# First version of the two-adapter-layer kernel: on-chip planning, grouped weight passes, then base plus low-rank layer, in hand-synchronised Bass

A Trainium2 kernel in raw Bass, reviewed for correctness before it was run.

## The reference

~~~python
import numpy as np
import jax
import jax.numpy as jnp
def _softmax(x, axis=-1):
    return jax.nn.softmax(x, axis=axis)
def _gelu(x):
    return jax.nn.gelu(x, approximate=True)
def _silu(x):
    return jax.nn.silu(x)
def _sigmoid(x):
    return jax.nn.sigmoid(x)
def _layernorm(x, axis=-1, eps=1e-05):
    m = jnp.mean(x, axis=axis, keepdims=True)
    v = jnp.var(x, axis=axis, keepdims=True)
    return (x - m) / jnp.sqrt(v + eps)
def _scatter_add(tgt, idx, src, axis=0):
    return tgt.at[idx].add(src)
def _segment_sum(src, seg, n):
    return jax.ops.segment_sum(src, seg, n)
kernel_name = 'mk_cond_resid_d2_seqx_r8_b74d69'
def setup_inputs(seed: int=0):
    np.random.seed(seed)
    _w = jnp.asarray
    def _rec_inputs():
        import jax
        import jax.numpy as jnp
        _rk = jax.random.key(seed)
        x = -7.109e-05 + 0.9999 * jax.random.normal(jax.random.fold_in(_rk, 1), (64, 32, 512), jnp.float32)
        _lenS = 32 - jax.random.randint(jax.random.fold_in(_rk, 7), (64,), 0, max(1, 32 // 4) + 1, jnp.int32)
        _lenS2 = 32 - jax.random.randint(jax.random.fold_in(_rk, 8), (64,), 0, max(1, 32 // 4) + 1, jnp.int32)
        itok_B_0_15 = jax.random.randint(jax.random.fold_in(_rk, 11), (64,), 0, 16, jnp.int32)
        itok_B_0_23 = jax.random.randint(jax.random.fold_in(_rk, 12), (64,), 0, 24, jnp.int32)
        return (x, itok_B_0_15, itok_B_0_23)
    x, itok_B_0_15, itok_B_0_23 = _rec_inputs()
    def _L0_cond_setup():
        import jax, jax.numpy as jnp
        import numpy as np
        MAX_LORAS = 16
        IN, OUT = (512, 512)
        B, S = (8, 256)
        key = jax.random.key(seed)
        k1, k2, k3 = jax.random.split(key, 3)
        x = jax.random.normal(k1, (B, S, IN), dtype=jnp.float32)
        adapter_ids = jax.random.randint(k2, (B,), 0, MAX_LORAS)
        weight = jax.random.normal(k3, (MAX_LORAS, OUT, IN), dtype=jnp.float32) * 0.02
        return {'x': x, 'adapter_ids': adapter_ids, 'weight': weight}
    _L0_cond_all = _L0_cond_setup()
    _L0_cond_in = {k: v for k, v in _L0_cond_all.items() if k in ('weight',)}
    del _L0_cond_all
    def _L1_cond_setup():
        import jax, jax.numpy as jnp
        import numpy as np
        R = 16
        ALPHA = 32
        SCALING = ALPHA / R
        SLOTS = 32
        IN_F = 512
        OUT_F = 512
        B, T = (8, 128)
        key = jax.random.key(seed)
        k1, k2, k3, k4, k5, k6 = jax.random.split(key, 6)
        x = jax.random.normal(k1, (B, T, IN_F), dtype=jnp.float32)
        adapter_mapping = jax.random.randint(k2, (B,), 0, SLOTS, dtype=jnp.int32)
        W = jax.random.normal(k3, (OUT_F, IN_F), dtype=jnp.float32) * 0.02
        b = jax.random.normal(k4, (OUT_F,), dtype=jnp.float32) * 0.02
        lora_As = jax.random.normal(k5, (SLOTS, IN_F, R), dtype=jnp.float32) * 0.02
        lora_Bs = jax.random.normal(k6, (SLOTS, R, OUT_F), dtype=jnp.float32) * 0.02
        return {'x': x, 'adapter_mapping': adapter_mapping, 'W': W, 'b': b, 'lora_As': lora_As, 'lora_Bs': lora_Bs}
    _L1_cond_all = _L1_cond_setup()
    _L1_cond_in = {k: v for k, v in _L1_cond_all.items() if k in ('W', 'b', 'lora_As', 'lora_Bs')}
    del _L1_cond_all
    return {'x': x, 'itok_B_0_15': itok_B_0_15, 'itok_B_0_23': itok_B_0_23, 'L0_cond_weight': _L0_cond_in['weight'], 'L1_cond_W': _L1_cond_in['W'], 'L1_cond_b': _L1_cond_in['b'], 'L1_cond_lora_As': _L1_cond_in['lora_As'], 'L1_cond_lora_Bs': _L1_cond_in['lora_Bs']}
def reference(x, itok_B_0_15, itok_B_0_23, L0_cond_weight, L1_cond_W, L1_cond_b, L1_cond_lora_As, L1_cond_lora_Bs):
    import jax
    import jax.numpy as jnp
    def _L0_cond_ref(x, adapter_ids, weight):
        import jax, jax.numpy as jnp
        import numpy as np
        MAX_LORAS = 16
        IN, OUT = (512, 512)
        B, S = (8, 256)
        w = weight[adapter_ids]
        return jnp.einsum('bsi,boi->bso', x, w)
    def _L1_cond_ref(x, adapter_mapping, W, b, lora_As, lora_Bs):
        import jax, jax.numpy as jnp
        import numpy as np
        R = 16
        ALPHA = 32
        SCALING = ALPHA / R
        SLOTS = 32
        IN_F = 512
        OUT_F = 512
        B, T = (8, 128)
        base_out = jnp.einsum('bti,oi->bto', x, W) + b
        A = lora_As[adapter_mapping]
        Bm = lora_Bs[adapter_mapping]
        lora_h = jnp.einsum('bti,bir->btr', x, A)
        lora_out = jnp.einsum('btr,bro->bto', lora_h, Bm)
        return base_out + lora_out * SCALING
    x = x + _L0_cond_ref(x, itok_B_0_15, L0_cond_weight)
    x = x + _L1_cond_ref(x, itok_B_0_23, L1_cond_W, L1_cond_b, L1_cond_lora_As, L1_cond_lora_Bs)
    return x
_drawn_inputs = setup_inputs
def setup_inputs(seed=0):
    import zlib
    import numpy as np
    out = dict(_drawn_inputs(seed))
    spreads = {}
    factors = {'L1_cond_b': 3.658}
    for name, (base, spread) in spreads.items():
        noise = np.random.default_rng([zlib.crc32(name.encode()), seed]).standard_normal(out[name].shape)
        drawn = base * np.exp(spread * noise) if base else spread * noise
        out[name] = jnp.asarray(drawn.astype(out[name].dtype))
    for name, factor in factors.items():
        out[name] = (out[name] * factor).astype(out[name].dtype)
    return out
~~~

## The kernel

A first version; none has passed the check yet.

The kernel sorts the 64 samples by their first-layer adapter on the chip and packs up to four samples of one adapter into a 128-token unit, so each unit loads one 512x512 weight. It stores the result transposed in `x1T` in sorted order, then runs the base layer with its residual folded into the diagonal of W, plus a masked low-rank product for eight samples at a time. Matmuls run on float32r high and low parts (three products) to keep float32 accuracy. Run-time loops with absolute semaphore counts pipeline the five engines, and indirect DMAs gather the inputs and scatter the outputs.

~~~python
import concourse.bass as bass
from concourse import mybir
from contextlib import ExitStack
B, T, D = 64, 32, 512
NA, SLOTS, R = 16, 32, 16
SCALING = 2.0
P = 128
C = D // P
G = P // T
MAXU = NA + (B - NA) // G
TABU = MAXU + 2
NSLOT = G * TABU
TILES = B // G
PAIRS = TILES // 2
NW = 4
RANKS = B + G
LT, IOTA, K4, B32, P32, P16, ODD, EVEN, ONE, MASK, IDENT = 0, 64, 192, 208, 240, 241, 242, 243, 244, 308, 564
NCONST = IDENT + P
PLAN_ONEHOT, PLAN_ALL = 3, 19
T_ADAPTER, T_RANK, T_COUNT = 0, 32, 64
def two_adapter_layers(nc, x, meta, weights, w1, bias, lora_a, lora_b, consts, out):
    f32, f32r, i32 = mybir.dt.float32, mybir.dt.float32r, mybir.dt.int32
    ALU, ACT, AX = mybir.AluOpType, mybir.ActivationFunctionType, mybir.AxisListType
    ctx = ExitStack()
    with ctx:
        def sb(name, shape, dt=f32):
            return ctx.enter_context(nc.sbuf_tensor(name, shape, dt))
        def bank(name):
            return ctx.enter_context(nc.psum_tensor(name, [P, 512], f32))
        def sem(name):
            return ctx.enter_context(nc.semaphore(name))
        cst = sb("cst", [P, NCONST])
        ident = cst[:, IDENT:IDENT + P]
        mt = sb("mt", [B, 66], i32)
        mf = sb("mf", [B, 66])
        same = sb("same", [B, B])
        within = sb("within", [B, 1])
        onehot = sb("onehot", [B, NA])
        below = sb("below", [B, NA])
        count = sb("count", [B, NA])
        fours = sb("fours", [B, NA, NA])
        units_of = sb("units_of", [B, NA])
        prod = sb("prod", [B, 2, NA])
        before = sb("before", [B, 2])
        n_units = sb("n_units", [B, 1])
        slot_rank = sb("slot_rank", [B, 2])
        rank_m = sb("rank_m", [B, 1])
        place = sb("place", [B, NSLOT + B])
        m16 = sb("m16", [B, 32])
        table = sb("table", [1, 96], i32)
        rows = sb("rows", [P, TABU + TILES], i32)
        odd_part = sb("odd_part", [P, PAIRS])
        even_part = sb("even_part", [P, PAIRS])
        lora_rows = sb("lora_rows", [P, PAIRS], i32)
        w_raw = sb("w_raw", [P, NW, C, D])
        w_hi = sb("w_hi", [P, 2, C, D], f32r)
        w_lo = sb("w_lo", [P, 2, C, D], f32r)
        w1_raw = sb("w1_raw", [P, C, D])
        w1_hi = sb("w1_hi", [P, C, D], f32r)
        w1_lo = sb("w1_lo", [P, C, D], f32r)
        x_tok = sb("x_tok", [P, 4, D])
        xT_hi = sb("xT_hi", [P, 2, D], f32r)
        xT_lo = sb("xT_lo", [P, 2, D], f32r)
        y_tok = sb("y_tok", [P, 2, D])
        x1T = sb("x1T", [P, C, RANKS * T])
        x1_hi = sb("x1_hi", [P, 2, C, 2 * P], f32r)
        x1_lo = sb("x1_lo", [P, 2, C, 2 * P], f32r)
        a_raw = sb("a_raw", [P, 2, D])
        b_raw = sb("b_raw", [P, 2, D])
        a_hi = sb("a_hi", [P, D], f32r)
        a_lo = sb("a_lo", [P, D], f32r)
        b_hi = sb("b_hi", [P, D], f32r)
        b_lo = sb("b_lo", [P, D], f32r)
        h_own = sb("h_own", [P, 2 * P])
        h_hi = sb("h_hi", [P, 2 * P], f32r)
        h_lo = sb("h_lo", [P, 2 * P], f32r)
        bias_sb = sb("bias_sb", [P, D])
        o_tok = sb("o_tok", [P, 4, D])
        Y = [bank("Y0"), bank("Y1")]
        YT = [bank("YT0"), bank("YT1")]
        XT = [bank("XT0"), bank("XT1")]
        Hb = bank("Hb")
        S = bank("S")
        counts_ps = S[0:B, 0:NA]
        table_ps = S[0:1, 32:32 + 96]
        rows_ps = S[:, 128:128 + TABU + TILES]
        lora_ps = Hb[:, 0:2 * PAIRS]
        s_cst, s_meta, s_w1, s_bias = sem("s_cst"), sem("s_meta"), sem("s_w1"), sem("s_bias")
        w_in = [sem(f"w_in{k}") for k in range(NW)]
        x_in = [sem(f"x_in{k}") for k in range(4)]
        a_in = [sem(f"a_in{k}") for k in range(2)]
        b_in = [sem(f"b_in{k}") for k in range(2)]
        o_out = [sem(f"o_out{k}") for k in range(4)]
        s_plan = sem("s_plan")
        counts_ready = sem("counts_ready")
        tables_ps_ready = sem("tables_ps_ready")
        table_ready = sem("table_ready")
        lora_rows_ready = sem("lora_rows_ready")
        x_turned, x_hi_ready, x_lo_ready = sem("x_turned"), sem("x_hi_ready"), sem("x_lo_ready")
        w_hi_ready = sem("w_hi_ready")
        w_loA_ready, w_loB_ready = sem("w_loA_ready"), sem("w_loB_ready")
        mm_done, y_ready, y_turned, x1_ready = sem("mm_done"), sem("y_ready"), sem("y_turned"), sem("x1_ready")
        w1_diag, w1_hi_ready, w1_lo_ready = sem("w1_diag"), sem("w1_hi_ready"), sem("w1_lo_ready")
        x1_hi_ready, x1_lo_ready = sem("x1_hi_ready"), sem("x1_lo_ready")
        a_turned, a_hi_ready, a_lo_ready = sem("a_turned"), sem("a_hi_ready"), sem("a_lo_ready")
        b_hi_ready, b_lo_ready = sem("b_hi_ready"), sem("b_lo_ready")
        h_done, h_own_ready, h_hi_ready, h_lo_ready = sem("h_done"), sem("h_own_ready"), sem("h_hi_ready"), sem("h_lo_ready")
        tile_done = sem("tile_done")
        o_ready = [sem("o_ready0"), sem("o_ready1")]
        row_at = sb("row_at", [P, 4], i32)
        lora_at = sb("lora_at", [P, 2], i32)
        out_at = sb("out_at", [P, 4], i32)
        block = ctx.enter_context(nc.Block())
        def all_units(eng, unit):
            n = eng.value_load(table[0:1, T_COUNT:T_COUNT + 1], min_val=NA, max_val=MAXU)
            ran = eng.alloc_register(f"ran_{eng.engine.name}")
            last_k = eng.alloc_register(f"last_k_{eng.engine.name}")
            unit(0, 0)
            unit(1, 1)
            with eng.Fori(2, n, 4) as v:
                unit(v, 2)
                unit(v + 1, 3)
                eng.reg_mov(ran, v + 2)
                eng.reg_mov(last_k, 2)
                with eng.If(v + 2 < n):
                    unit(v + 2, 0)
                    unit(v + 3, 1)
                    eng.reg_mov(ran, v + 4)
                    eng.reg_mov(last_k, 0)
            return eng.snap(ran, min_val=NA, max_val=MAXU), eng.snap(last_k, min_val=0, max_val=2)
        def all_pairs(eng, pair):
            with eng.Fori(0, PAIRS // 2 - 1) as half:
                g = 2 * half
                pair(g, 0, False)
                pair(g + 1, 1, False)
            pair(PAIRS - 2, 0, False)
            pair(PAIRS - 1, 1, True)
        @block.sync
        def _(sp):
            sp.dma_start(mt[:, :], meta).then_inc(s_meta, 16)
            sp.dma_start(cst[:, :], consts).then_inc(s_cst, 16)
            sp.dma_start(w1_raw[:, :, :], w1).then_inc(s_w1, 16)
            sp.dma_start(bias_sb[:, :], bias).then_inc(s_bias, 16)
            sp.wait_ge(table_ready, 4)
            def adapter_in(u, k):
                a = sp.value_load(table[0:1, bass.ds(T_ADAPTER + u, 1)], min_val=0, max_val=NA - 1)
                if not isinstance(u, int):
                    sp.wait_ge(w_loA_ready, u - 3)
                    sp.wait_ge(w_loB_ready, u - 3)
                sp.dma_start(w_raw[:, k, :, :], weights[bass.ds(a, 1), :, :, :]).then_inc(w_in[k], 16)
            n = sp.value_load(table[0:1, T_COUNT:T_COUNT + 1], min_val=NA, max_val=MAXU)
            for u in range(4):
                adapter_in(u, u)
            with sp.Fori(4, n, 4) as v:
                adapter_in(v, 0)
                adapter_in(v + 1, 1)
                with sp.If(v + 2 < n):
                    adapter_in(v + 2, 2)
                    adapter_in(v + 3, 3)
        @block.gpsimd
        def _(pool):
            def gather_x(u, k):
                if isinstance(u, int):
                    at = rows[:, u:u + 1]
                else:
                    pool.wait_ge(y_ready, u - 3)
                    pool.tensor_copy(row_at[:, k:k + 1], rows[:, bass.ds(u, 1)])
                    pool.drain()
                    at = row_at[:, k:k + 1]
                pool.indirect_dma_start(x_tok[:, k, :], None, x, bass.IndirectOffsetOnAxis(ap=at, axis=0))\
                    .then_inc(x_in[k], 16)
            def gather_lora(g, k):
                if isinstance(g, int):
                    at = lora_rows[:, g:g + 1]
                else:
                    pool.tensor_copy(lora_at[:, k:k + 1], lora_rows[:, bass.ds(g, 1)])
                    pool.drain()
                    at = lora_at[:, k:k + 1]
                pool.indirect_dma_start(a_raw[:, k, :], None, lora_a, bass.IndirectOffsetOnAxis(ap=at, axis=0))\
                    .then_inc(a_in[k], 16)
                pool.indirect_dma_start(b_raw[:, k, :], None, lora_b, bass.IndirectOffsetOnAxis(ap=at, axis=0))\
                    .then_inc(b_in[k], 16)
            pool.wait_ge(table_ready, 4)
            for u in range(2):
                gather_x(u, u)
            pool.wait_ge(w1_hi_ready, 1)
            pool.tensor_tensor(w1_lo[:, :, :], w1_raw[:, :, :], w1_hi[:, :, :], ALU.subtract).then_inc(w1_lo_ready, 1)
            def unit(u, k):
                q = k % 2
                pool.wait_ge(w_hi_ready, 2 * u + 1)
                pool.tensor_tensor(w_lo[:, q, 2:4, :], w_raw[:, k, 2:4, :], w_hi[:, q, 2:4, :], ALU.subtract)\
                    .then_inc(w_loB_ready, 1)
                gather_x(u + 2, (k + 2) % 4)
            n = pool.value_load(table[0:1, T_COUNT:T_COUNT + 1], min_val=NA, max_val=MAXU)
            unit(0, 0)
            unit(1, 1)
            pool.wait_ge(lora_rows_ready, 1)
            for g in range(2):
                gather_lora(g, g)
            with pool.Fori(2, n, 4) as v:
                unit(v, 2)
                unit(v + 1, 3)
                with pool.If(v + 2 < n):
                    unit(v + 2, 0)
                    unit(v + 3, 1)
            def pair(g, k, last):
                for s in range(2):
                    slot = 2 * k + s
                    pool.wait_ge(o_ready[s], g + 1)
                    if isinstance(g, int):
                        at = rows[:, TABU + 2 * g + s:TABU + 2 * g + s + 1]
                    else:
                        pool.wait_ge(o_out[slot], 8 * (g - k))
                        pool.tensor_copy(out_at[:, slot:slot + 1], rows[:, bass.ds(TABU + 2 * g + s, 1)])
                        pool.drain()
                        at = out_at[:, slot:slot + 1]
                    pool.indirect_dma_start(out, bass.IndirectOffsetOnAxis(ap=at, axis=0), o_tok[:, slot, :], None)\
                        .then_inc(o_out[slot], 16)
                if not isinstance(g, int):
                    pool.wait_ge(a_turned, g + 1)
                    pool.wait_ge(b_hi_ready, g + 1)
                    pool.wait_ge(b_lo_ready, g + 1)
                    gather_lora(g + 2, k)
            all_pairs(pool, pair)
            for k in range(4):
                pool.wait_ge(o_out[k], 16 * TILES // 4)
        @block.scalar
        def _(act):
            act.wait_ge(w1_diag, C)
            act.activation(w1_hi[:, :, :], w1_raw[:, :, :], ACT.Copy).then_inc(w1_hi_ready, 1)
            def take_x1(u, k):
                r = act.value_load(table[0:1, bass.ds(T_RANK + u, 1)], min_val=0, max_val=B)
                act.wait_ge(y_turned, u + 1)
                act.wait_ge(x1_ready, u)
                act.activation(x1T[:, :, bass.ds(T * r, P)], YT[k % 2][:, :].rearrange("p (c t) -> p c t", c=C),
                               ACT.Copy).then_inc(x1_ready, 1)
            def unit(u, k):
                q = k % 2
                act.wait_ge(w_in[k], 4 * (u - k) + 16)
                if k >= 2 or not isinstance(u, int):
                    act.wait_ge(mm_done, u - 1)
                act.activation(w_hi[:, q, 2:4, :], w_raw[:, k, 2:4, :], ACT.Copy).then_inc(w_hi_ready, 1)
                act.activation(w_hi[:, q, 0:2, :], w_raw[:, k, 0:2, :], ACT.Copy).then_inc(w_hi_ready, 1)
                if not isinstance(u, int):
                    take_x1(u - 2, k)
                act.wait_ge(x_turned, u + 1)
                act.activation(xT_hi[:, q, :], XT[q][:, :], ACT.Copy).then_inc(x_hi_ready, 1)
            act.wait_ge(table_ready, 4)
            n, _ = all_units(act, unit)
            take_x1(n - 2, 0)
            take_x1(n - 1, 1)
            def round_a(g):
                act.wait_ge(a_turned, g + 1)
                act.wait_ge(h_done, g)
                act.activation(a_hi[:, :], S[:, :], ACT.Copy).then_inc(a_hi_ready, 1)
            def round_b(g, k):
                act.wait_ge(b_in[k], 8 * (g - k) + 16)
                act.wait_ge(tile_done, 2 * g)
                act.activation(b_hi[:, :], b_raw[:, k, :], ACT.Copy).then_inc(b_hi_ready, 1)
            act.wait_ge(x1_ready, n)
            act.activation(x1_hi[:, 0, :, :], x1T[:, :, 0:2 * P], ACT.Copy).then_inc(x1_hi_ready, 1)
            round_a(0)
            round_b(0, 0)
            def pair(g, k, last):
                act.wait_ge(h_own_ready, g + 1)
                act.wait_ge(tile_done, 2 * g)
                act.activation(h_hi[:, :], h_own[:, :], ACT.Copy).then_inc(h_hi_ready, 1)
                if not last:
                    act.activation(x1_hi[:, 1 - k, :, :], x1T[:, :, bass.ds(2 * P * (g + 1), 2 * P)], ACT.Copy)\
                        .then_inc(x1_hi_ready, 1)
                    round_a(g + 1)
                    round_b(g + 1, 1 - k)
            all_pairs(act, pair)
        @block.tensor
        def _(pe):
            pe.wait_ge(s_cst, 16)
            pe.wait_ge(s_plan, PLAN_ONEHOT)
            pe.matmul(counts_ps, cst[0:B, ONE:ONE + B], onehot[:, :], start=True, stop=True).then_inc(counts_ready, 1)
            pe.wait_ge(s_plan, PLAN_ALL)
            pe.matmul(table_ps[:, T_ADAPTER:T_ADAPTER + TABU], mf[:, 64:65], place[:, 0:NSLOT:G], start=True, stop=True)
            pe.matmul(table_ps[:, T_RANK:T_RANK + TABU], rank_m[:, :], place[:, 0:NSLOT:G], start=True, stop=True)
            for j in range(G):
                mm = pe.matmul(rows_ps[T * j:T * j + T, :], cst[0:B, B32:B32 + T], place[:, j:NSLOT + B:G],
                               start=True, stop=True)
            mm.then_inc(tables_ps_ready, 1)
            for j in range(G):
                for e in range(2):
                    mm = pe.matmul(lora_ps[T * j:T * j + T, PAIRS * e:PAIRS * (e + 1)], m16[:, :],
                                   place[:, NSLOT + 2 * j + e:NSLOT + B:8], start=True, stop=True)
            mm.then_inc(tables_ps_ready, 1)
            def turn_x(u, k):
                pe.wait_ge(x_in[k], 4 * (u - k) + 16)
                if k >= 2 or not isinstance(u, int):
                    pe.wait_ge(x_lo_ready, u - 1)
                for c in range(C):
                    mm = pe.transpose(XT[k % 2][:, P * c:P * c + P], x_tok[:, k, P * c:P * c + P], ident)
                mm.then_inc(x_turned, 1)
            def turn_y(u, k):
                q = k % 2
                pe.wait_ge(y_ready, u + 1)
                if k >= 2 or not isinstance(u, int):
                    pe.wait_ge(x1_ready, u - 1)
                for c in range(C):
                    mm = pe.transpose(YT[q][:, P * c:P * c + P], y_tok[:, q, P * c:P * c + P], ident)
                mm.then_inc(y_turned, 1)
            def unit(u, k):
                q = k % 2
                for c in range(C):
                    if c == 0:
                        pe.wait_ge(x_lo_ready, u + 1)
                        pe.wait_ge(w_loA_ready, u + 1)
                    if c == 2:
                        if not (isinstance(u, int) and u == 0):
                            turn_y(u - 1, (k - 1) % 4)
                        turn_x(u + 1, (k + 1) % 4)
                        pe.wait_ge(w_loB_ready, u + 1)
                    xc = slice(P * c, P * c + P)
                    pe.matmul(Y[q][:, :], xT_hi[:, q, xc], w_hi[:, q, c, :], start=(c == 0), stop=False)
                    pe.matmul(Y[q][:, :], xT_hi[:, q, xc], w_lo[:, q, c, :], start=False, stop=False)
                    mm = pe.matmul(Y[q][:, :], xT_lo[:, q, xc], w_hi[:, q, c, :], start=False, stop=(c == C - 1))
                mm.then_inc(mm_done, 1)
            def turn_a(g, k):
                pe.wait_ge(a_in[k], 8 * (g - k) + 16)
                pe.wait_ge(a_lo_ready, g)
                for c in range(C):
                    mm = pe.transpose(S[:, P * c:P * c + P], a_raw[:, k, P * c:P * c + P], ident)
                mm.then_inc(a_turned, 1)
            turn_x(0, 0)
            n, _ = all_units(pe, unit)
            turn_y(n - 1, 1)
            pe.wait_ge(lora_rows_ready, 1)
            turn_a(0, 0)
            pe.wait_ge(w1_lo_ready, 1)
            def pair(g, k, last):
                pe.wait_ge(x1_lo_ready, g + 1)
                pe.wait_ge(a_lo_ready, g + 1)
                for c in range(C):
                    ac = slice(P * c, P * c + P)
                    pe.matmul(Hb[:, 0:2 * P], a_hi[:, ac], x1_hi[:, k, c, :], start=(c == 0), stop=False)
                    pe.matmul(Hb[:, 0:2 * P], a_hi[:, ac], x1_lo[:, k, c, :], start=False, stop=False)
                    mm = pe.matmul(Hb[:, 0:2 * P], a_lo[:, ac], x1_hi[:, k, c, :], start=False, stop=(c == C - 1))
                mm.then_inc(h_done, 1)
                for s in range(2):
                    pe.wait_ge(o_ready[s], g)
                    ts = slice(P * s, P * s + P)
                    for c in range(C):
                        pe.matmul(Y[s][:, :], x1_hi[:, k, c, ts], w1_hi[:, c, :], start=(c == 0), stop=False)
                        pe.matmul(Y[s][:, :], x1_hi[:, k, c, ts], w1_lo[:, c, :], start=False, stop=False)
                        pe.matmul(Y[s][:, :], x1_lo[:, k, c, ts], w1_hi[:, c, :], start=False, stop=False)
                    if s == 0:
                        if not last:
                            turn_a(g + 1, 1 - k)
                        pe.wait_ge(h_lo_ready, g + 1)
                        pe.wait_ge(b_lo_ready, g + 1)
                        pe.wait_ge(b_hi_ready, g + 1)
                    pe.matmul(Y[s][:, :], h_hi[:, ts], b_hi[:, :], start=False, stop=False)
                    pe.matmul(Y[s][:, :], h_hi[:, ts], b_lo[:, :], start=False, stop=False)
                    pe.matmul(Y[s][:, :], h_lo[:, ts], b_hi[:, :], start=False, stop=True).then_inc(tile_done, 1)
            all_pairs(pe, pair)
        @block.vector
        def _(dve):
            steps = [0]
            def step(ins):
                steps[0] += 1
                ins.then_inc(s_plan, 1)
                dve.wait_ge(s_plan, steps[0])
            iota = cst[0:B, IOTA:IOTA + P]
            dve.wait_ge(s_meta, 16)
            step(dve.tensor_copy(mf[:, :], mt[:, :]))
            dve.wait_ge(s_cst, 16)
            step(dve.scalar_tensor_tensor(same[:, :], mf[:, 0:B], mf[:, 64:65], cst[0:B, LT:LT + B],
                                          ALU.is_equal, ALU.mult))
            step(dve.tensor_scalar(onehot[:, :], iota[:, 0:NA], mf[:, 64:65], None, ALU.is_equal))
            assert steps[0] == PLAN_ONEHOT
            step(dve.tensor_scalar(below[:, :], iota[:, 0:NA], mf[:, 64:65], None, ALU.is_lt))
            step(dve.tensor_reduce(within[:, :], same[:, :], AX.X, ALU.add))
            step(dve.tensor_scalar(m16[:, :], cst[0:B, ONE:ONE + 32], mf[:, 65:66], float(R), ALU.mult, ALU.mult))
            dve.wait_ge(counts_ready, 1)
            step(dve.tensor_copy(count[:, :], counts_ps))
            step(dve.tensor_tensor(fours[:, :, :], count[:, :].unsqueeze(2).to_broadcast([B, NA, NA]),
                                   cst[0:B, K4:K4 + NA].unsqueeze(1).to_broadcast([B, NA, NA]), ALU.is_gt))
            step(dve.tensor_reduce(units_of[:, :], fours[:, :, :], AX.X, ALU.add))
            step(dve.tensor_tensor(prod[:, 0, :], units_of[:, :], below[:, :], ALU.mult))
            step(dve.tensor_tensor(prod[:, 1, :], count[:, :], below[:, :], ALU.mult))
            step(dve.tensor_reduce(before[:, :], prod[:, :, :], AX.X, ALU.add))
            step(dve.tensor_reduce(n_units[:, :], units_of[:, :], AX.X, ALU.add))
            step(dve.scalar_tensor_tensor(slot_rank[:, 0:1], before[:, 0:1], float(G), within[:, :], ALU.mult, ALU.add))
            step(dve.tensor_tensor(slot_rank[:, 1:2], before[:, 1:2], within[:, :], ALU.add))
            step(dve.tensor_scalar(rank_m[:, :], slot_rank[:, 1:2], float(-B), None, ALU.add))
            step(dve.tensor_scalar(place[:, 0:NSLOT], iota[:, 0:NSLOT], slot_rank[:, 0:1], None, ALU.is_equal))
            step(dve.tensor_scalar(place[:, NSLOT:NSLOT + B], iota[:, 0:B], slot_rank[:, 1:2], None, ALU.is_equal))
            step(dve.tensor_copy(table[:, T_COUNT:T_COUNT + 1], n_units[0:1, :]))
            assert steps[0] == PLAN_ALL
            dve.wait_ge(tables_ps_ready, 1)
            dve.tensor_copy(table[:, T_ADAPTER:T_ADAPTER + TABU], table_ps[:, T_ADAPTER:T_ADAPTER + TABU])\
                .then_inc(table_ready, 1)
            dve.tensor_scalar(rows[:, :], rows_ps, cst[:, P32:P32 + 1], None, ALU.add).then_inc(table_ready, 1)
            dve.tensor_scalar(table[:, T_RANK:T_RANK + TABU], table_ps[:, T_RANK:T_RANK + TABU], float(B), None,
                              ALU.add).then_inc(table_ready, 2)
            dve.wait_ge(tables_ps_ready, 2)
            dve.tensor_scalar(odd_part[:, :], lora_ps[:, PAIRS:2 * PAIRS], cst[:, ODD:ODD + 1], cst[:, P16:P16 + 1],
                              ALU.mult, ALU.add).then_inc(s_plan, 1)
            dve.tensor_scalar(even_part[:, :], lora_ps[:, 0:PAIRS], cst[:, EVEN:EVEN + 1], None, ALU.mult)\
                .then_inc(s_plan, 1)
            dve.wait_ge(s_plan, PLAN_ALL + 2)
            dve.tensor_tensor(lora_rows[:, :], even_part[:, :], odd_part[:, :], ALU.add).then_inc(lora_rows_ready, 1)
            dve.wait_ge(s_w1, 16)
            for c in range(C):
                block_c = w1_raw[:, c, P * c:P * c + P]
                dve.tensor_tensor(block_c, block_c, ident, ALU.add).then_inc(w1_diag, 1)
            def add_x(u, q, x_of_u):
                dve.wait_ge(mm_done, u + 1)
                dve.tensor_tensor(y_tok[:, q, :], Y[q][:, :], x_of_u, ALU.add).then_inc(y_ready, 1)
            def unit(u, k):
                q = k % 2
                if not isinstance(u, int):
                    add_x(u - 2, q, x_tok[:, (k - 2) % 4, :])
                dve.wait_ge(w_hi_ready, 2 * u + 2)
                dve.tensor_tensor(w_lo[:, q, 0:2, :], w_raw[:, k, 0:2, :], w_hi[:, q, 0:2, :], ALU.subtract)\
                    .then_inc(w_loA_ready, 1)
                dve.wait_ge(x_hi_ready, u + 1)
                dve.tensor_tensor(xT_lo[:, q, :], XT[q][:, :], xT_hi[:, q, :], ALU.subtract).then_inc(x_lo_ready, 1)
            n, k = all_units(dve, unit)
            x_flat = x_tok[:, :, :].rearrange("p k d -> p (k d)")
            for q in range(2):
                add_x(n - 2 + q, q, x_flat[:, bass.ds(D * (k + q), D)])
            dve.wait_ge(x1_hi_ready, 1)
            dve.tensor_tensor(x1_lo[:, 0, :, :], x1T[:, :, 0:2 * P], x1_hi[:, 0, :, :], ALU.subtract).then_inc(x1_lo_ready, 1)
            dve.wait_ge(a_hi_ready, 1)
            dve.tensor_tensor(a_lo[:, :], S[:, :], a_hi[:, :], ALU.subtract).then_inc(a_lo_ready, 1)
            dve.wait_ge(b_hi_ready, 1)
            dve.tensor_tensor(b_lo[:, :], b_raw[:, 0, :], b_hi[:, :], ALU.subtract).then_inc(b_lo_ready, 1)
            dve.wait_ge(s_bias, 16)
            def pair(g, k, last):
                dve.wait_ge(h_done, g + 1)
                dve.wait_ge(h_lo_ready, g)
                dve.tensor_tensor(h_own[:, :], Hb[:, 0:2 * P], cst[:, MASK:MASK + 2 * P], ALU.mult).then_inc(h_own_ready, 1)
                dve.wait_ge(h_hi_ready, g + 1)
                dve.tensor_tensor(h_lo[:, :], h_own[:, :], h_hi[:, :], ALU.subtract).then_inc(h_lo_ready, 1)
                if not last:
                    dve.wait_ge(x1_hi_ready, g + 2)
                    dve.tensor_tensor(x1_lo[:, 1 - k, :, :], x1T[:, :, bass.ds(2 * P * (g + 1), 2 * P)],
                                      x1_hi[:, 1 - k, :, :], ALU.subtract).then_inc(x1_lo_ready, 1)
                    dve.wait_ge(a_hi_ready, g + 2)
                    dve.tensor_tensor(a_lo[:, :], S[:, :], a_hi[:, :], ALU.subtract).then_inc(a_lo_ready, 1)
                for s in range(2):
                    slot = 2 * k + s
                    dve.wait_ge(tile_done, 2 * g + s + 1)
                    dve.wait_ge(o_out[slot], 8 * (g - k))
                    dve.tensor_tensor(o_tok[:, slot, :], Y[s][:, :], bias_sb[:, :], ALU.add).then_inc(o_ready[s], 1)
                if not last:
                    dve.wait_ge(b_hi_ready, g + 2)
                    dve.tensor_tensor(b_lo[:, :], b_raw[:, 1 - k, :], b_hi[:, :], ALU.subtract).then_inc(b_lo_ready, 1)
            all_pairs(dve, pair)
def constants():
    import numpy as np
    p = np.arange(P)
    c = np.zeros((P, NCONST), np.float32)
    b = np.arange(B)
    c[:B, LT:LT + B] = b[None, :] < b[:, None]
    c[:, IOTA:IOTA + P] = p[None, :]
    c[:, K4:K4 + NA] = G * np.arange(NA)
    c[:, B32:B32 + T] = T * p[:, None]
    c[:, P32], c[:, P16] = p % T, p % R
    c[:, ODD], c[:, EVEN] = p // R % 2, 1 - p // R % 2
    c[:, ONE:ONE + B] = 1
    c[:, MASK:MASK + 2 * P] = SCALING * (p[:, None] // R == np.arange(2 * P)[None, :] // T)
    c[:, IDENT:IDENT + P] = np.eye(P)
    return c
def kernel(x, itok_B_0_15, itok_B_0_23, L0_cond_weight, L1_cond_W, L1_cond_b, L1_cond_lora_As, L1_cond_lora_Bs):
    import numpy as np
    import concourse.bacc as bacc
    from concourse.bass_utils import run_bass_kernel_spmd
    ids, ms = np.asarray(itok_B_0_15), np.asarray(itok_B_0_23)
    turned = np.asarray(L0_cond_weight).transpose(0, 2, 1).reshape(NA, C, P, D).transpose(0, 2, 1, 3)
    arrays = {
        "x": np.ascontiguousarray(x).reshape(B * T, D),
        "meta": np.concatenate([np.broadcast_to(ids[None, :], (B, B)), ids[:, None], ms[:, None]], axis=1),
        "weights": turned,
        "w1": np.asarray(L1_cond_W).T.reshape(C, P, D).transpose(1, 0, 2),
        "bias": np.broadcast_to(np.asarray(L1_cond_b)[None, :], (P, D)),
        "lora_a": np.asarray(L1_cond_lora_As).transpose(0, 2, 1).reshape(SLOTS * R, D),
        "lora_b": np.asarray(L1_cond_lora_Bs).reshape(SLOTS * R, D),
        "consts": constants(),
    }
    arrays = {k: np.ascontiguousarray(v) for k, v in arrays.items()}
    nc = bacc.Bacc("TRN2", target_bir_lowering=False, num_devices=1)
    args = [nc.dram_tensor(k, v.shape, mybir.dt.from_np(v.dtype), kind="ExternalInput").ap() for k, v in arrays.items()]
    out = nc.dram_tensor("out", (B * T, D), mybir.dt.float32, kind="ExternalOutput").ap()
    two_adapter_layers(nc, *args, out)
    r = run_bass_kernel_spmd(nc, [arrays], core_ids=[0])
    return r.results[0]["out"].reshape(B, T, D)
~~~

## The check

The check is the build for the chip, then a run in the instruction-level simulator with its race detector on. The run must end, and the outputs must be finite and agree with the reference within bounds. The ways it can end:

A. it passes
B. a data race: two accesses to the same memory (SBUF, PSUM or DRAM) that nothing orders, a PSUM bank conflict among them
C. a semaphore race: a wait that different increments can meet, or an increment or clear that is not ordered with a wait and can change what the wait sees
D. deadlock or hang: instructions wait on each other for ever, whether the build finds the cycle, the simulator stops, or the run times out
E. NaN or inf turns up in an output or on the way
F. wrong values: finite, but they differ from the reference by more than the check allows
G. a read of memory that was never written or still holds another tile's data, or an access out of bounds
H. the build refuses the kernel: no space, an operand or instruction that the hardware rules do not allow, or a check of the builder such as low-precision accumulation
I. the chip stops the program with an error

## The review, before the run

**Planning.** `units_of` is ceil(count/4), so n lies between 16 and 28, which matches `min_val=NA, max_val=MAXU`. The `step` calls number 3 at `onehot` and 19 at the table count, so both asserts hold. Strided slices agree: `place[:, j:NSLOT + B:G]` has 46 columns, as does `rows_ps`, and the lora slices have 8. Empty slots gather rows of sample 0, so they are finite. Units are written in rank order under `act.wait_ge(x1_ready, u)`, so a later unit overwrites a partial unit's surplus columns. A padding unit has rank 64 and ends at 64·32+128 = 2176, exactly the width of `x1T`.

**Trip counts.** For n=16 the unit loop ends with `ran`=16, `last_k`=2. For n=17 it runs 18 units with `last_k`=0. SP loads 16 and 18 weights respectively. `gather_x(u + 2)` reaches column 29, inside TABU=30. The tail `x_flat` slots 2,3 or 0,1 match.

**Unit pipeline.**
- `w_raw[k]` is reloaded after `w_loA_ready` and `w_loB_ready` reach u-3. DVE had waited for both high halves.
- `w_hi`, `w_lo`, `xT_hi` and `xT_lo` reuse is covered by `mm_done >= u-1`, directly or through ACT.
- `Y[q]`: PE waits for `x_lo_ready >= u+1`, which DVE raises after `add_x(u-2)`.
- `XT`: PE waits for `x_lo_ready >= u-1`, and DVE reads only after ACT has, so no two engines share the bank.
- `YT` is guarded by `x1_ready`. `y_tok[q]` is guarded by `mm_done >= u+1`, because `turn_y(u-2)` precedes it on PE.
- Cycle check at unit 1: PE's `turn_y(0)` needs `y_ready` 1. DVE raises it at the top of unit 2, after `mm_done` 1. No cycle appears there or in the tail.

**Pair pipeline.**
- `Hb`: the next write needs `x1_lo_ready >= g+1`, raised after DVE's masked read. `S`: `turn_a` waits for `a_lo_ready`.
- `a_hi` waits for `h_done`. `b_hi`, `h_hi` and `x1_hi` wait for `tile_done`. `h_own` has an explicit `dve.wait_ge(h_lo_ready, g)`.
- Eight increments each reach the a, b and x1 semaphores. `a_in[1]` at g=7 needs 8·6+16 = 64, which is four DMAs.
- `o_out` ends at 64 per slot, as awaited. Each DMA semaphore has one transfer in flight, which avoids the shared-semaphore trap in the Trainium skill's page on DMA bandwidth and descriptors.

**PSUM.** Eight full banks are allocated. Planning results share `S` and `Hb` as single `start=True` products. The Trainium skill's PSUM page says a start clears written bits and not data, so earlier columns survive. Accumulation groups in `Y` and `Hb` are never interleaved with another start in their own bank.

**Space and layout.** SBUF comes to about 198,000 bytes per partition, below about 208 KiB. The transposes of the weights and A, the mask `p // R == col // T`, and the output row columns `TABU + 2g + s` are consistent.

**Numerics.** Planning uses small integers, exact in float32. Dropping only the low·low product is harmless. No unwritten column of `x1T` is read, since pairs stop at column 2048.

**Doubtful places.**
- `pool.tensor_copy(row_at...)`, `pool.drain()`, then an indirect DMA that reads the index. Only the drain orders write and read. A drain waits for the engine to go idle, so it should hold, but the race detector must honour it. This place deserves the least trust.
- `.then_inc(table_ready, 2)` on a DVE instruction. The arithmetic is right (1+1+2 = 4), but the Trainium skill's overview lists compute increments as 1, so a builder could object.
- `weights[bass.ds(a, 1), :, :, :]` is [1,128,4,512] against a [128,4,512] destination. Element order agrees; a strict shape check would refuse it.
- Concurrent scatters into `out` touch distinct rows. They race only if the detector takes the whole tensor.
- `w_lo` in float32r is written by Pool, a less usual producer of that dtype.

None of these is a demonstrated fault, and the dependency graph closes everywhere it was traced.

Chances: A 57%, B 12%, C 4%, D 5%, E 1%, F 4%, G 2%, H 14%, I 1%.

Forecast: A

## The result

The version passed the check.

## Why

The result is one pass. No earlier try and no run with a part left out is shown, so the reasons below come from the code. Every slip named here was not run.

**Weights in the unit loop.** ACT rounds the `2:4` half first and the `0:2` half second, each adding one to `w_hi_ready`. Pool's `pool.wait_ge(w_hi_ready, 2 * u + 1)` therefore means the upper half, and DVE's `2 * u + 2` means both. Swapping the two activations would let Pool subtract a half that is still being written.

A reload of `w_raw[:, k]` needs `sp.wait_ge(w_loA_ready, u - 3)` and the matching `w_loB_ready` wait. Unit u-4 makes each count u-3. A wait on u-4 would let the load overwrite a slot still being read.

**Progress.** In ACT's `unit`, `take_x1(u - 2, k)` comes before the activation that writes `xT_hi`. It needs `y_turned` at u-1, which PE raises inside unit u-1. Had it drained unit u-1, it would need `y_turned` at u, raised inside PE's unit u after the wait for `x_lo_ready` at u+1. That count comes from DVE, which needs the `xT_hi` that ACT writes only afterwards. The four steps would form a cycle.

**Run-time table.** PE has no wait on `table_ready` before its `value_load`. That load reads `T_COUNT` alone, which DVE writes in planning step 19, and PE has already passed `pe.wait_ge(s_plan, PLAN_ALL)`. A second chain runs through `turn_x(0, 0)`, which waits for `x_in[0]`: Pool issues that gather only after `pool.wait_ge(table_ready, 4)`.

**`x1T`.** Partial units write 128 columns, and later units replace the surplus. `act.wait_ge(x1_ready, u)` orders these overlapping writes. `RANKS = B + G` gives 68·32 = 2176 columns, exactly where a padding unit at rank 64 ends. With only `B` ranks, that write would leave the tensor.

**Outputs.** `o_tok` is protected by DVE's `dve.wait_ge(o_out[slot], 8 * (g - k))`, not by Pool's wait of the same count, which stands after the tile has been computed. In the last two pairs g is a Python int and Pool skips its wait; DVE's still holds, with 48 for three finished scatters. With DVE's wait, a tile is not overwritten during its scatter.

**PSUM.** DVE copies `counts_ps` before `s_plan` can reach 19, and PE writes the tables into `S` only after `pe.wait_ge(s_plan, PLAN_ALL)`. Later, `pe.wait_ge(a_lo_ready, g)` stops `turn_a` from replacing `S` before DVE has read it.

**Builder doubts.** The pass settles several: `.then_inc(table_ready, 2)`, the [1,128,4,512] DMA source, Pool writing float32r, and `pool.drain()` between index copy and indirect DMA were all accepted. The drains were reached, since n is at least 16 and three loop trips of pairs always run.

**Not settled.** The value of n is not shown, so it is unknown whether a padding unit ran. The numerical margin is not shown either, nor which waits are redundant.

## On a chip

A simulator pass leaves open whether `pool.drain()` alone makes `row_at`, `lora_at` and `out_at` visible to descriptor generation on the chip, and whether the chip's float32r rounding gives the same high and low parts. This rests on the code, which puts nothing but the drain between copy and DMA and relies on the rounded copy; no chip run is shown.

## The review in hindsight

The forecast was right. The deciding step was to take the absolute counts buffer by buffer and to check both endings of the unit loop: n=16 with `last_k`=2, and n=17 running 18 units with `last_k`=0. The width check of `x1T` at 2176 closed the padding case with a number.

It ranked `pool.drain()` as the least trusted place and gave the builder 14%. Both were fair, because the code alone does not show how the detector or builder treats them.

Two chains were left out. PE reads `T_COUNT` from `table` without a wait on `table_ready`, and the order comes from its earlier wait for `s_plan` at `PLAN_ALL`. Pool also skips its `o_out` wait when g is an int, and DVE's earlier wait is what covers this. The `o_out` paragraph gave only the final total of 64.

The line "No cycle appears there or in the tail" was argued at unit 1 only. A general chain for ACT's `take_x1(u - 2, k)` would have supported it better. The weight and mask layouts were called consistent without a derivation, though they are.

## What to carry to other kernels

In a hand-synchronised kernel with absolute counts, write down for each wait which instruction brings the count to that value, and check the order in which one engine raises a shared count. Follow reads with no wait of their own back through the same engine's earlier waits, and through other engines, to a completed producer. For loops with a run-time bound, work out the smallest case and the odd ending, including the padding trip's last address. A DMA semaphore proves landing only at its full sixteen, so keep one transfer in flight per semaphore where a wait has to prove a single transfer.
